# A change to a kernel

A Trainium2 kernel in raw Bass. Each change is traced through the code before it is run; then its result is given, and at the end why.

## The kernel

This version passes the check below. Parts that the changes do not touch are left out, as marked.

~~~python
from contextlib import ExitStack
import concourse.bass as bass
from concourse import mybir
F32 = mybir.dt.float32
F32R = mybir.dt.float32r
BF16 = mybir.dt.bfloat16
I32 = mybir.dt.int32
ALU = mybir.AluOpType
ACT = mybir.ActivationFunctionType
AX = mybir.AxisListType
P = 128
D = 512
C = D // P
BATCH, SEQ = 8, 1024
TILES = BATCH * SEQ // P
PER_BATCH = SEQ // P
KINDS, SCALES = 5, 3
ROWS = BATCH + KINDS + SCALES
PARTS = 3
QUAD = 32
TROWS = PARTS * QUAD
EPS = 1e-5
DEMOD_EPS = 1e-8
CLAMP = 256.0
GAIN = 1.0 / 16.0
UNROLL = 2
FIRST = 4
LAST = TILES - 4
def build(nc, x, x_turned, sel, idx_pw, idx_kj, pw_table, kj_table, mlp_x, mem_w1, noi_w1, res_w1, mlp_w2, mlp_rows, beta_rows,
          int_w1, int_w2, norm_rows, aw, weight_t, affine_t, affine_b, eye, sel_cmp, out):
    with ExitStack() as ctx:
        def sb(name, shape, dt=F32):
            return ctx.enter_context(nc.sbuf_tensor(name, shape, dt))
        def sem(name):
            return ctx.enter_context(nc.semaphore(name))
        batch_rows_dram = nc.dram_tensor("batch_rows_dram", (BATCH, 2 * D), F32, kind="Internal").ap()
        wname = ("x", "t", "s", "h", "w2", "l1")
        with ExitStack() as before:
            early_hi = {n: before.enter_context(nc.sbuf_tensor(f"early_hi_{n}", [P, C, D], F32))[:] for n in wname}
            raw_w = {n: before.enter_context(nc.sbuf_tensor(f"raw_{n}", [P, C, D], F32))[:] for n in wname}
        w_hi = {n: sb(f"w_hi_{n}", [P, C, D], F32R) for n in wname}
        w_lo = {n: sb(f"w_lo_{n}", [P, C, D], F32R) for n in wname}
        norm_g = sb("norm_g", [P, 4, D])
        ident = sb("ident", [P, P])
        row_table = sb("row_table", [TROWS, D], BF16)
        cmp = sb("cmp", [TROWS, 1])
        pw_ids = sb("pw_ids", [P, TILES], I32)
        kj_ids = sb("kj_ids", [P, 2, TILES], I32)
        kj_index = sb("kj_index", [P, TILES], I32)
        half = sb("half", [P, 1])
        batch_rows = sb("batch_rows", [P, 2, 2 * D])
        work = sb("work", [P, 22 * D])
        place = [0]
# ... lines 54 to 57 left out
        gb, gk, z = [None, None], [None, None], [None, None]
        gb[0] = carve(2)
        gk[0] = carve(3)
        z[0] = carve(1)
        gk[1], z[1] = carve(3), carve(1)
        gb[1], xb = carve(2), carve(2)
# ... lines 64 to 76 left out
        ve = {n: sb(f"ve_{n}", [P, 2, 1]) for n in "xau"}
        rs = {n: sb(f"rs_{n}", [P, 2, 1]) for n in "xau"}
# ... lines 79 to 81 left out
        wn_in, wr_in, wt_squares = stage[2], stage[3], stage[3]
# ... lines 83 to 86 left out
        mh = sb("mh", [TROWS, D])
        mhT = sb("mhT", [P, C, TROWS])
        rowT = sb("rowT", [P, 6, C, ROWS])
        beta = sb("beta", [QUAD, 4, D])
        style, dcoef = beta[:, 0, :], beta[:, 1, :]
        newton = beta[:, 2, :]
        b1r = beta[0:ROWS, 3, :]
        sqT = mhT[:, :, 0:QUAD]
        soft = sb("soft", [P, 4, 8])
        wsm = soft[:, 3, 0:6]
        pre = ctx.enter_context(nc.psum_tensor("pre", [P, 2, D], F32))
        tb = ctx.enter_context(nc.psum_tensor("tb", [P, 4, D], F32))
        pu = ctx.enter_context(nc.psum_tensor("pu", [P, D], F32))
        py = ctx.enter_context(nc.psum_tensor("py", [P, D], F32))
        table_sum = py[0:ROWS, :]
        ld = {n: sem(f"ld_{n}") for n in (
            "aw", "mx", "mem", "noi", "res", "mlp_b1", "mlp_rest", "beta", "aff", "affb", "m0", "m1", "m2", "ident", "norm",
            "cmp", "ids", "l1", "w_m", "w_n", "w_r", "w_h", "w_t", "w_s", "w_w2")}
# ... lines 105 to 107 left out
        c_var, c_rs, c_ready, c_tr, rowT_c = (sem(n) for n in ("c_var", "c_rs", "c_ready", "c_tr", "rowT_c"))
        styles_mm, styles_ready, styles_sq, sq_tr, sqT_ready = (
            sem(n) for n in ("styles_mm", "styles_ready", "styles_sq", "sq_tr", "sqT_ready"))
        wt_sq, dco_mm, dco_in, dco_root, dco_ready = (sem(n) for n in ("wt_sq", "dco_mm", "dco_in", "dco_root", "dco_ready"))
        style_stored, dcoef_stored = sem("style_stored"), sem("dcoef_stored")
        beta_tr, rowT_b = sem("beta_tr"), sem("rowT_b")
        table_mm = {n: sem(f"table_mm_{n}") for n in "htsmnr"}
        table_ready = sem("table_ready")
        hi_done = {n: sem(f"hi_done_{n}") for n in wname}
        lo_done = {n: sem(f"lo_done_{n}") for n in wname}
        wm_scaled, wn_added, wx_sum = sem("wm_scaled"), sem("wn_added"), sem("wx_sum")
        dve_step = sem("dve_step")
        half_set, kj_ready = sem("half_set"), sem("kj_ready")
# ... lines 121 to 131 left out
        rstd_ready = {n: sem(f"rstd_ready_{n}") for n in "xau"}
        z_ready, zg_ready, a_ready, zh_ready = sem("z_ready"), sem("zg_ready"), sem("a_ready"), sem("zh_ready")
        t_ready, s_ready, h_ready = sem("t_ready"), sem("s_ready"), sem("h_ready")
# ... lines 135 to 141 left out
        def at_least(eng, s, n):
            if not isinstance(n, int) or n > 0:
                eng.wait_ge(s, n)
        def loaded(eng, sems, t, u):
            eng.wait_ge(sems[u], (t - u) * 8 + 16)
        def apart(eng):
            eng.wait_ge(ld["ident"], 16)
        def value(eng, n):
            return n if isinstance(n, int) else eng.to_reg(n)
        def batch_of(t):
            return t // PER_BATCH
# ... lines 153 to 157 left out
        def iterate(eng, body, between=None):
            for i in range(FIRST):
                body(i, i % 2)
                if i == 0 and between:
                    between()
            with eng.Fori(FIRST, LAST, UNROLL) as i:
                for k in range(UNROLL):
                    body(i + k, k)
            for i in range(LAST, TILES + 2):
                body(i, i % 2)
        def has(t):
            return not isinstance(t, int) or 0 <= t < TILES
# ... lines 170 to 187 left out
        def _(sp):
            def put(name, place, source):
                sp.dma_start(place, source).then_inc(ld[name], 16)
            def square(w):
                return w.rearrange("(c p) d -> p c d", p=P)
# ... lines 193 to 195 left out
            put("mem", mlp_w1_in[:, 0:2, :], square(mem_w1))
            put("aw", soft[:, 0, 0:6], aw.rearrange("(a k) -> a k", a=1).to_broadcast([P, 6]))
            put("mlp_b1", mrows[:, 0, :], mlp_rows[:, 0, :])
            put("ident", ident[:], eye)
            put("m0", mlp_w2_in[0], square(mlp_w2[0]))
            put("ids", pw_ids[:], idx_pw)
            put("ids", kj_ids[:], idx_kj)
            sp.dma_start(xt[:, 0, :], x[0:P, :]).then_inc(x_loaded[0], 16)
            put("beta", beta[:], beta_rows)
            put("m1", mlp_w2_in[1], square(mlp_w2[1]))
# ... lines 206 to 219 left out
            def load(t, u):
# ... lines 221 to 225 left out
                at_least(sp, onehot_ready, t - 1)
                sp.dma_start(sel_in[:, u, :], sel[:, bass.ds(t * P, P)]).then_inc(sel_loaded[u], 16)
                apart(sp)
                at_least(sp, lo_ready["x"], t - 1)
                sp.dma_start(xturn[:, u, :, :], x_turned[:, bass.ds(t * P, P)].rearrange("(c p) t -> p c t", p=P)).then_inc(xturn_loaded[u], 16)
            def load_row(b, what, used, arrived):
                apart(sp)
                at_least(sp, used, (b - 1) * PER_BATCH)
                if isinstance(b, int):
                    place = batch_rows[:, b % 2, what * D:(what + 1) * D]
                else:
                    place = batch_rows[:].rearrange("p b d -> p (b d)")[:, bass.ds((b % 2) * (2 * D) + what * D, D)]
                row = batch_rows_dram[bass.ds(b, 1), what * D:(what + 1) * D]
                sp.dma_start(place, row.to_broadcast([P, D])).then_inc(arrived, 16)
            def load_rows(b):
                load_row(b, 0, x1s_ready, style_loaded)
                load_row(b, 1, ys_ready, dcoef_loaded)
            def store(t, u):
                apart(sp)
                sp.wait_ge(out_ready, t + 1)
                sp.dma_start(out[bass.ds(t * P, P), :], yo[:, u, :]).then_inc(out_stored[u], 16)
            load(1, 1)
            put("norm", norm_g[:], norm_rows.rearrange("(a k) d -> a k d", a=1).to_broadcast([P, 4, D]))
            put("l1", raw_w["l1"], square(weight_t))
            put("w_w2", raw_w["w2"], square(int_w2))
            sp.wait_ge(styles_ready, 1)
            sp.dma_start(batch_rows_dram[:, 0:D], style[0:BATCH, :]).then_inc(style_stored, 16)
            sp.wait_ge(style_stored, 16)
            load_row(0, 0, x1s_ready, style_loaded)
            def step(i, u):
                if has(i + 2):
                    load(i + 2, u)
                if has(i - 2):
                    store(i - 2, u)
            for i in range(PER_BATCH):
                if i == 2:
                    sp.wait_ge(dco_ready, 1)
                    sp.dma_start(batch_rows_dram[:, D:2 * D], dcoef[0:BATCH, :]).then_inc(dcoef_stored, 16)
                    sp.wait_ge(dcoef_stored, 16)
                    load_row(0, 1, ys_ready, dcoef_loaded)
                step(i, i % 2)
# ... lines 267 to 277 left out
        def _(pool):
# ... lines 279 to 282 left out
            def gather(t, u):
                at_least(pool, h_ready, t - 1)
                at_least(pool, turned["h"], t - 1)
                count = value(pool, 2 * t + 2)
                nc.gpsimd.tensor_copy(ids_now[:, u:u + 1], pw_ids[:, bass.ds(t, 1)]).then_inc(ids_copied, 1)
                nc.gpsimd.tensor_copy(ids_now[:, 2 + u:3 + u], kj_index[:, bass.ds(t, 1)]).then_inc(ids_copied, 1)
                apart(pool)
                pool.wait_ge(ids_copied, count)
                pool.indirect_dma_start(gb[u].rearrange("p n d -> p (n d)"), None, pw_table,
                                        bass.IndirectOffsetOnAxis(ids_now[:, u:u + 1], 0)).then_inc(gb_loaded[u], 16)
                pool.indirect_dma_start(gk[u].rearrange("p n d -> p (n d)"), None, kj_table,
                                        bass.IndirectOffsetOnAxis(ids_now[:, 2 + u:3 + u], 0)).then_inc(gk_loaded[u], 16)
            def rstd(n, t, u):
                pool.wait_ge(var_ready[n], t + 1)
                nc.gpsimd.tensor_tensor(rs[n][:, u, :], ve[n][:, u, :], half[:], ALU.pow).then_inc(rstd_ready[n], 1)
            def ahead(f, v, between=None):
                rstd("x", f, v)
                if between:
                    between()
                pool.wait_ge(z_ready, f + 1)
                loaded(pool, gb_loaded, f, v)
                nc.gpsimd.tensor_tensor(gb[v][:, 0, :], z[v][:, 0, :], gb[v][:, 0, :], ALU.mult).then_inc(zg_ready, 1)
                pool.wait_ge(zg_ready, f + 1)
                nc.gpsimd.tensor_tensor(gb[v][:, 0, :], gb[v][:, 0, :], gb[v][:, 1, :], ALU.add).then_inc(a_ready, 1)
                rstd("a", f, v)
            def add_be(f, v):
                loaded(pool, x_loaded, f, v)
                at_least(pool, x1_ready, f - 1)
                nc.gpsimd.tensor_tensor(xb[:, v, :], xt[:, v, :], norm_g[:, 1, :], ALU.add).then_inc(xb_ready, 1)
            gather(0, 0)
            def rstd_mlps():
                pool.wait_ge(c_var, 1)
                nc.gpsimd.tensor_tensor(rs["u"][0:TROWS, 0, :], ve["u"][0:TROWS, 0, :], half[0:TROWS, :], ALU.pow).then_inc(c_rs, 1)
            ahead(0, 0, rstd_mlps)
            pool.wait_ge(c_ready, 1)
            pool.wait_ge(styles_ready, 1)
            gather(1, 1)
            pool.wait_ge(ld["norm"], 16)
            add_be(0, 0)
            def low_w2():
                pool.wait_ge(hi_done["w2"], 1)
                nc.gpsimd.tensor_tensor(w_lo["w2"][:], raw_w["w2"], w_hi["w2"][:].bitcast(F32), ALU.subtract).then_inc(lo_done["w2"], 1)
            def body(i, u):
                f, v = i + 1, 1 - u
                if has(f):
                    ahead(f, v)
                if has(i + 2):
                    gather(i + 2, u)
                if has(i - 1):
                    rstd("u", i - 1, v)
                if has(i - 2) and not draining(i):
                    finish(pool, nc.gpsimd, i - 2, u)
                if has(i - 1) and not draining(i):
                    style_in(pool, nc.gpsimd, i - 1, v)
                if has(f):
                    add_be(f, v)
            iterate(pool, body, low_w2)
        @block.scalar
        def _(act):
            act.wait_ge(aw_max, 1)
            nc.scalar.activation(soft[:, 1, 0:6], soft[:, 0, 0:6], ACT.Exp, bias=soft[:, 2, 0:1]).then_inc(aw_exp, 1)
            act.wait_ge(mlp1_add, 1)
            nc.scalar.activation(mh[:], mh[:], ACT.Silu).then_inc(mlp_h, 1)
            def high(n, scale=None):
                nc.scalar.activation(w_hi[n][:], raw_w[n], ACT.Copy, scale=1.0 if scale is None else scale).then_inc(hi_done[n], 1)
            def split(n, bank, t):
                act.wait_ge(turned[n], t + 1)
                at_least(act, mm_done[n], t)
                nc.scalar.activation(lhs_hi[n][:].rearrange("p c t -> p (c t)"), tb[:, bank, :], ACT.Copy).then_inc(hi_ready[n], 1)
            def split_x(t, u):
                loaded(act, xturn_loaded, t, u)
                at_least(act, mm_done["x"], t)
                nc.scalar.activation(lhs_hi["x"][:], xturn[:, u, :, :], ACT.Copy).then_inc(hi_ready["x"], 1)
            split_x(0, 0)
            act.wait_ge(aw_ready, 1)
            act.wait_ge(ld["w_h"], 16)
            high("h", wsm[:, 0:1])
            act.wait_ge(ld["w_t"], 16)
            high("t", wsm[:, 1:2])
            split("t", 1, 0)
            act.wait_ge(ld["w_m"], 16)
            act.wait_ge(mlp2_mm, 3)
            nc.scalar.activation(wx_part, raw_w["x"], ACT.Copy, scale=wsm[:, 2:3]).then_inc(wm_scaled, 1)
            act.wait_ge(ld["w_s"], 16)
            high("s", wsm[:, 5:6])
            act.wait_ge(wx_sum, 1)
            high("x")
            act.wait_ge(ld["l1"], 16)
            high("l1")
            act.wait_ge(ld["w_w2"], 16)
            high("w2")
            act.wait_ge(table_mm["r"], 1)
            nc.scalar.activation(wt_squares, raw_w["l1"], ACT.Square).then_inc(wt_sq, 1)
            def root():
                act.wait_ge(dco_in, 1)
                nc.scalar.activation(newton, dcoef, ACT.Sqrt).then_inc(dco_root, 1)
            def body(i, u):
                if has(i - 1):
                    split("w2", 0, i - 1)
                if has(i):
                    split("s", 1, i)
                if has(i - 2):
                    split("l1", 2, i - 2)
                if has(i):
                    split("h", 3, i)
                if has(i + 1):
                    split_x(i + 1, 1 - u)
                    split("t", 1, i + 1)
                if has(i):
                    act.wait_ge(mm_done["h"], i + 1)
                    at_least(act, turned["w2"], i)
                    nc.scalar.activation(hid[:, 0, :], pre[:, u, :], ACT.Silu).then_inc(hid_ready, 1)
            iterate(act, body, root)
        @block.vector
        def _(dve):
            steps = [0]
            def link(ins):
                steps[0] += 1
                ins.then_inc(dve_step, 1)
                dve.wait_ge(dve_step, steps[0])
            dve.wait_ge(ld["aw"], 16)
            link(nc.vector.tensor_reduce(soft[:, 2, 1:2], soft[:, 0, 0:6], AX.X, ALU.max))
            nc.vector.tensor_scalar(soft[:, 2, 0:1], soft[:, 2, 1:2], -1.0, None, ALU.mult).then_inc(aw_max, 1)
            dve.wait_ge(aw_exp, 1)
            link(nc.vector.tensor_reduce(soft[:, 2, 2:3], soft[:, 1, 0:6], AX.X, ALU.add))
            link(nc.vector.reciprocal(soft[:, 2, 3:4], soft[:, 2, 2:3]))
            nc.vector.tensor_scalar(wsm, soft[:, 1, 0:6], soft[:, 2, 3:4], None, ALU.mult).then_inc(aw_ready, 1)
            dve.wait_ge(ld["ids"], 32)
            nc.vector.scalar_tensor_tensor(out=kj_index[:], in0=kj_ids[:, 0, :], scalar=float(SCALES), in1=kj_ids[:, 1, :],
                                           op0=ALU.mult, op1=ALU.add).then_inc(kj_ready, 1)
            nc.vector.memset(row_table[:], 0.0)
            link(nc.vector.memset(rowT[:], 0.0))
            dve.wait_ge(mlp1_mm, 1)
            dve.wait_ge(ld["mlp_b1"], 16)
            nc.vector.tensor_tensor(mh[:], tb[0:TROWS, 3, :], mrows[:, 0, :], ALU.add).then_inc(mlp1_add, 1)
            dve.wait_ge(h_tr, 1)
            nc.vector.tensor_copy(mhT[:].rearrange("p c r -> p (c r)"), tb[:, 0, 0:C * TROWS]).then_inc(hT_ready, 1)
            def moments(n, src, t, u):
                count = value(dve, t + 1)
                nc.vector.bn_stats(raw[n][:, u, :], src).then_inc(stats[n], 1)
                apart(dve)
                dve.wait_ge(stats[n], count)
                nc.vector.bn_aggr(mv[n][:, u, :], raw[n][:, u, :]).then_inc(meanvar[n], 1)
                dve.wait_ge(meanvar[n], t + 1)
                nc.vector.tensor_scalar(ve[n][:, u, :], mv[n][:, u, 1:2], EPS, None, ALU.add).then_inc(var_ready[n], 1)
            def low_part(n, bank, t):
                dve.wait_ge(hi_ready[n], t + 1)
                nc.vector.tensor_tensor(lhs_lo[n][:].rearrange("p c t -> p (c t)"), tb[:, bank, :],
                                        lhs_hi[n][:].rearrange("p c t -> p (c t)").bitcast(F32), ALU.subtract).then_inc(lo_ready[n], 1)
            def low_x(t, u):
                dve.wait_ge(hi_ready["x"], t + 1)
                nc.vector.tensor_tensor(lhs_lo["x"][:], xturn[:, u, :, :], lhs_hi["x"][:].bitcast(F32), ALU.subtract).then_inc(lo_ready["x"], 1)
            def normal(f, v):
                dve.wait_ge(rstd_ready["x"], f + 1)
                at_least(dve, zg_ready, f - 1)
                at_least(dve, s_ready, f - 1)
                nc.vector.tensor_scalar(z[v][:, 0, :], xt[:, v, :], mv["x"][:, v, 0:1], rs["x"][:, v, :],
                                        ALU.subtract, ALU.mult).then_inc(z_ready, 1)
            def gated(f, v):
                dve.wait_ge(z_ready, f + 1)
                loaded(dve, gk_loaded, f, v)
                nc.vector.tensor_tensor(gk[v][:, 1, :], z[v][:, 0, :], gk[v][:, 1, :], ALU.mult).then_inc(t_ready, 1)
                nc.vector.tensor_tensor(gk[v][:, 2, :], z[v][:, 0, :], gk[v][:, 2, :], ALU.mult).then_inc(s_ready, 1)
                loaded(dve, sel_loaded, f, v)
                at_least(dve, mm_done["h"], f - 1)
                nc.vector.tensor_scalar(onehot[:, v, :], sel_in[:, v, :], cmp[:, 0:1], None, ALU.is_equal).then_inc(onehot_ready, 1)
            def second_normal(f, v):
                dve.wait_ge(rstd_ready["a"], f + 1)
                nc.vector.tensor_scalar(gb[v][:, 0, :], gb[v][:, 0, :], mv["a"][:, v, 0:1], rs["a"][:, v, :],
                                        ALU.subtract, ALU.mult).then_inc(zh_ready, 1)
                dve.wait_ge(zh_ready, f + 1)
                nc.vector.tensor_tensor(gk[v][:, 0, :], gb[v][:, 0, :], gk[v][:, 0, :], ALU.mult).then_inc(h_ready, 1)
            loaded(dve, x_loaded, 0, 0)
            moments("x", xt[:, 0, :], 0, 0)
# ... lines 457 to 459 left out
            for k, unit in enumerate((0, 1, 5)):
                src = tb[:, 2, k * C * ROWS:(k + 1) * C * ROWS].rearrange("p (c r) -> p c r", c=C)
                nc.vector.tensor_scalar(rowT[:, unit, :, :], src, wsm[:, unit:unit + 1], None, ALU.mult).then_inc(rowT_b, 1)
            dve.wait_ge(mlp2_mm, 3)
            dve.wait_ge(ld["mlp_rest"], 16)
            link(nc.vector.tensor_tensor(mh[:], tb[0:TROWS, 3, :], mrows[:, 1, :], ALU.add))
            link(nc.vector.bn_stats(raw["u"][0:TROWS, 0, :], mh[:]))
            link(nc.vector.bn_aggr(mv["u"][0:TROWS, 0, :], raw["u"][0:TROWS, 0, :]))
            nc.vector.tensor_scalar(ve["u"][0:TROWS, 0, :], mv["u"][0:TROWS, 0, 1:2], EPS, None, ALU.add).then_inc(c_var, 1)
            dve.wait_ge(c_rs, 1)
            link(nc.vector.tensor_scalar(mh[:], mh[:], mv["u"][0:TROWS, 0, 0:1], rs["u"][0:TROWS, 0, :], ALU.subtract, ALU.mult))
            link(nc.vector.tensor_tensor(mh[:], mh[:], mrows[:, 2, :], ALU.mult))
            nc.vector.tensor_tensor(mh[:], mh[:], mrows[:, 3, :], ALU.add).then_inc(c_ready, 1)
            dve.wait_ge(ld["cmp"], 16)
            gated(0, 0)
            low_x(0, 0)
            dve.wait_ge(a_ready, 1)
            moments("a", gb[0][:, 0, :], 0, 0)
            second_normal(0, 0)
            flat = "p c d -> p (c d)"
            def low(n, scale):
                dve.wait_ge(hi_done[n], 1)
                nc.vector.scalar_tensor_tensor(out=w_lo[n][:].rearrange(flat), in0=raw_w[n].rearrange(flat), scalar=scale,
                                               in1=w_hi[n][:].bitcast(F32).rearrange(flat), op0=ALU.mult, op1=ALU.subtract).then_inc(lo_done[n], 1)
            dve.wait_ge(table_mm["h"], 1)
            low("h", wsm[:, 0:1])
            dve.wait_ge(c_tr, 1)
            for m in range(3):
                src = tb[:, 3, 0:C * TROWS].rearrange("p (c r) -> p c r", c=C)[:, :, QUAD * m:QUAD * m + BATCH]
                nc.vector.tensor_scalar(rowT[:, 2 + m, :, 0:BATCH], src, wsm[:, 2 + m:3 + m], None, ALU.mult).then_inc(rowT_c, 1)
            dve.wait_ge(styles_mm, 1)
            dve.wait_ge(ld["affb"], 16)
            nc.vector.scalar_tensor_tensor(out=style, in0=tb[0:QUAD, 2, :], scalar=GAIN, in1=affb,
                                           op0=ALU.mult, op1=ALU.add).then_inc(styles_ready, 1)
            dve.wait_ge(styles_ready, 1)
            nc.vector.tensor_tensor(dcoef, style, style, ALU.mult).then_inc(styles_sq, 1)
            dve.wait_ge(ld["w_n"], 16)
            dve.wait_ge(wm_scaled, 1)
            nc.vector.scalar_tensor_tensor(out=wx_part.rearrange(flat), in0=wn_in.rearrange(flat), scalar=wsm[:, 3:4],
                                           in1=wx_part.rearrange(flat), op0=ALU.mult, op1=ALU.add).then_inc(wn_added, 1)
            dve.wait_ge(table_mm["t"], 1)
            low("t", wsm[:, 1:2])
            dve.wait_ge(sq_tr, 1)
            nc.vector.tensor_copy(sqT, tb[:, 0, 0:C * QUAD].rearrange("p (c r) -> p c r", c=C)).then_inc(sqT_ready, 1)
            dve.wait_ge(ld["w_r"], 16)
            dve.wait_ge(wn_added, 1)
            dve.wait_ge(table_mm["m"], 1)
            nc.vector.scalar_tensor_tensor(out=raw_w["x"].rearrange(flat), in0=wr_in.rearrange(flat), scalar=wsm[:, 4:5],
                                           in1=wx_part.rearrange(flat), op0=ALU.mult, op1=ALU.add).then_inc(wx_sum, 1)
            low_part("t", 1, 0)
            low("x", 1.0)
            dve.wait_ge(table_mm["s"], 1)
            low("s", wsm[:, 5:6])
            dve.wait_ge(table_mm["r"], 1)
            link(nc.vector.tensor_tensor(b1r, table_sum, b1r, ALU.add))
            for k in range(PARTS):
                part = row_table[QUAD * k:QUAD * k + ROWS, :]
                if k + 1 == PARTS:
                    nc.vector.tensor_copy(part, b1r).then_inc(table_ready, 1)
                else:
                    link(nc.vector.tensor_copy(part, b1r))
                    link(nc.vector.tensor_copy(mh[0:ROWS, :], part))
                    link(nc.vector.tensor_tensor(b1r, b1r, mh[0:ROWS, :], ALU.subtract))
            dve.wait_ge(ld["norm"], 16)
            def low_l1():
                dve.wait_ge(wt_sq, 1)
                low("l1", 1.0)
            def demod_in():
                low_l1()
                dve.wait_ge(dco_mm, 1)
                nc.vector.tensor_scalar(dcoef, py[0:QUAD, :], DEMOD_EPS, None, ALU.add).then_inc(dco_in, 1)
            def demod_out():
                dve.wait_ge(dco_root, 1)
                r, q = newton, mh[0:QUAD, :]
                link(nc.vector.reciprocal(r, r))
                link(nc.vector.tensor_tensor(q, r, r, ALU.mult))
                link(nc.vector.tensor_tensor(q, q, dcoef, ALU.mult))
                link(nc.vector.tensor_scalar(q, q, -0.5, 1.5, ALU.mult, ALU.add))
                nc.vector.tensor_tensor(dcoef, q, r, ALU.mult).then_inc(dco_ready, 1)
            def body(i, u):
                f, v = i + 1, 1 - u
                if has(f):
                    loaded(dve, x_loaded, f, v)
                    moments("x", xt[:, v, :], f, v)
                if has(i - 1):
                    low_part("w2", 0, i - 1)
                if has(f):
                    normal(f, v)
                if has(i):
                    low_part("s", 1, i)
                if has(f):
                    gated(f, v)
                if has(i - 2):
                    low_part("l1", 2, i - 2)
                if has(i):
                    low_part("h", 3, i)
                if has(f):
                    dve.wait_ge(a_ready, f + 1)
                    moments("a", gb[v][:, 0, :], f, v)
                if has(i - 1):
                    t = i - 1
                    dve.wait_ge(mm_done["w2"], t + 1)
                    at_least(dve, turned["l1"], t)
                    nc.vector.tensor_tensor(vs[:, 0, :], pu[:], norm_g[:, 3, :], ALU.add).then_inc(u_ready, 1)
                    dve.wait_ge(u_ready, t + 1)
                    moments("u", vs[:, 0, :], t, v)
                if has(f):
                    second_normal(f, v)
                if has(i - 1):
                    nc.vector.scalar_tensor_tensor(out=vs[:, 0, :], in0=vs[:, 0, :], scalar=mv["u"][:, v, 0:1], in1=norm_g[:, 0, :],
                                                   op0=ALU.subtract, op1=ALU.mult).then_inc(v_ready, 1)
                    dve.wait_ge(rstd_ready["u"], t + 1)
                    dve.wait_ge(v_ready, t + 1)
                    dve.wait_ge(xb_ready, t + 1)
                    at_least(dve, out_ready, t - 1)
                    nc.vector.scalar_tensor_tensor(out=x1[:, v, :], in0=vs[:, 0, :], scalar=rs["u"][:, v, :], in1=xb[:, v, :],
                                                   op0=ALU.mult, op1=ALU.add).then_inc(x1_ready, 1)
                    if draining(i):
                        style_in(dve, nc.vector, t, v)
                if has(i - 2):
                    t = i - 2
                    dve.wait_ge(mm_done["l1"], t + 1)
                    dve.wait_ge(dcoef_loaded, batch_of(t) * 16 + 16)
                    if not isinstance(t, int) or t >= 2:
                        loaded(dve, out_stored, t - 2, u)
                    nc.vector.tensor_tensor(yo[:, u, :], py[:], batch_slot(t, 1), ALU.mult).then_inc(ys_ready, 1)
                    if draining(i):
                        finish(dve, nc.vector, t, u)
                if has(f):
                    low_x(f, v)
                    low_part("t", 1, f)
                if isinstance(i, int) and i == 1:
                    demod_out()
            iterate(dve, body, demod_in)
        @block.tensor
        def _(pe):
            pe.wait_ge(ld["mx"], 16)
            for m, n, chunks, rows in ((2, "res", (3,), 32), (1, "noi", (2,), 64), (0, "mem", (0, 1), P)):
                pe.wait_ge(ld[n], 16)
                for c in chunks:
                    last = pe.matmul(tb[QUAD * m:QUAD * (m + 1), 3, :], mx[0:rows, c, :], mlp_w1_in[0:rows, c, :],
                                     start=c == chunks[0], stop=c == chunks[-1])
            last.then_inc(mlp1_mm, 1)
            pe.wait_ge(ld["ident"], 16)
            pe.wait_ge(mlp_h, 1)
            for c in range(C):
                last = pe.transpose(tb[:, 0, c * TROWS:(c + 1) * TROWS], mh[:, c * P:(c + 1) * P], ident[0:TROWS, 0:TROWS])
            last.then_inc(h_tr, 1)
            def turn(n, bank, src):
                for c in range(C):
                    last = pe.transpose(tb[:, bank, c * P:(c + 1) * P], src[:, c * P:(c + 1) * P], ident[:])
                last.then_inc(turned[n], 1)
# ... lines 612 to 619 left out
            for k in range(3):
                for c in range(C):
                    at = (k * C + c) * ROWS
                    last = pe.transpose(tb[:, 2, at:at + ROWS], beta[0:ROWS, k, c * P:(c + 1) * P], ident[0:ROWS, 0:ROWS])
            last.then_inc(beta_tr, 1)
            def table(n, unit, w, first=False, last_one=False):
                pe.wait_ge(ld[f"w_{n}"], 16)
                for c in range(C):
                    last = pe.matmul(table_sum, rowT[:, unit, c, :], w[:, c, :],
                                     start=first and c == 0, stop=last_one and c == C - 1)
                last.then_inc(table_mm[n], 1)
            pe.wait_ge(rowT_b, 3)
            table("h", 0, raw_w["h"], first=True)
            pe.wait_ge(t_ready, 1)
            turn("t", 1, gk[0][:, 1, :])
            pe.wait_ge(ld["aff"], 16)
            for c in range(2):
                last = pe.matmul(tb[0:QUAD, 2, :], mx[:, c, :], aff_raw[:, c, :], start=c == 0, stop=c == 1)
            last.then_inc(styles_mm, 1)
            pe.wait_ge(c_ready, 1)
            for c in range(C):
                last = pe.transpose(tb[:, 3, c * TROWS:(c + 1) * TROWS], mh[:, c * P:(c + 1) * P], ident[0:TROWS, 0:TROWS])
            last.then_inc(c_tr, 1)
            table("t", 1, raw_w["t"])
            pe.wait_ge(rowT_c, 3)
            table("m", 2, raw_w["x"])
            pe.wait_ge(styles_sq, 1)
            for c in range(C):
                last = pe.transpose(tb[:, 0, c * QUAD:(c + 1) * QUAD], dcoef[:, c * P:(c + 1) * P], ident[0:QUAD, 0:QUAD])
            last.then_inc(sq_tr, 1)
            table("s", 5, raw_w["s"])
            table("n", 3, wn_in)
            table("r", 4, wr_in, last_one=True)
            def demod():
                pe.wait_ge(sqT_ready, 1)
                pe.wait_ge(wt_sq, 1)
                for c in range(C):
                    last = pe.matmul(py[0:QUAD, :], sqT[:, c, :], wt_squares[:, c, :], start=c == 0, stop=c == C - 1)
                last.then_inc(dco_mm, 1)
            def unit(n, t, dst, start, stop):
                if isinstance(t, int) and t == 0:
                    pe.wait_ge(lo_done[n], 1)
                passes = ((lhs_hi, w_hi), (lhs_hi, w_lo), (lhs_lo, w_hi))
                for c in range(C):
# ... lines 664 to 667 left out
            def body(i, u):
                v = 1 - u
                if has(i):
                    at_least(pe, hid_ready, i - 1)
                    pe.wait_ge(lo_ready["x"], i + 1)
                    unit("x", i, pre[:, u, :], True, False)
                if has(i - 1):
                    pe.wait_ge(hid_ready, i)
                    turn("w2", 0, hid[:, 0, :])
                if has(i):
                    pe.wait_ge(s_ready, i + 1)
                    pe.wait_ge(lo_ready["t"], i + 1)
                    turn("s", 1, gk[u][:, 2, :])
                    unit("t", i, pre[:, u, :], False, False)
                if has(i - 2):
                    pe.wait_ge(x1s_ready, i - 1)
                    at_least(pe, lo_ready["l1"], i - 2)
                    turn("l1", 2, vs[:, 0, :])
                if has(i):
                    pe.wait_ge(h_ready, i + 1)
                    at_least(pe, lo_ready["h"], i)
                    turn("h", 3, gk[u][:, 0, :])
                if has(i - 1):
                    pe.wait_ge(lo_ready["w2"], i)
                    at_least(pe, u_ready, i - 1)
                    unit("w2", i - 1, pu[:], True, True)
                if has(i - 2):
                    pe.wait_ge(lo_ready["l1"], i - 1)
                    if isinstance(i, int) and i == 2:
                        pe.wait_ge(dco_in, 1)
                    at_least(pe, ys_ready, i - 2)
                    unit("l1", i - 2, py[:], True, True)
                if has(i):
                    pe.wait_ge(lo_ready["s"], i + 1)
                    unit("s", i, pre[:, u, :], False, False)
                if has(i + 1):
                    pe.wait_ge(t_ready, i + 2)
                    turn("t", 1, gk[v][:, 1, :])
                if has(i):
                    pe.wait_ge(onehot_ready, i + 1)
                    if isinstance(i, int) and i == 0:
                        pe.wait_ge(table_ready, 1)
                    pe.matmul(pre[:, u, :], onehot[:, u, :], row_table[:], start=False, stop=False)
                    pe.wait_ge(lo_ready["h"], i + 1)
                    unit("h", i, pre[:, u, :], False, True)
            iterate(pe, body, demod)
def kernel(**inputs):
# ... lines 715 to 720 left out
    def by_tile(ids):
        return ids.reshape(TILES, P).T
    kinds, scales = a["itok_BxS_0_4"], a["mask_BxS_ik0"]
    sel = np.full((TROWS, BATCH * SEQ), -1, np.int32)
    cmp = np.zeros((TROWS, 1), f32)
# ... lines 726 to 737 left out
        for k, row in enumerate(("b1", "b2", "g", "be")):
            mlp_rows[QUAD * m:QUAD * (m + 1), k] = g[f"{n}_{row}"]
    beta = np.zeros((QUAD, 4, D), f32)
# ... lines 741 to 744 left out
    arrays = {
# ... lines 746 to 748 left out
        "idx_pw": by_tile(a["itok_BxS_0_999"]),
        "idx_kj": np.stack([by_tile(kinds), by_tile(scales)], 1),
        "pw_table": np.concatenate([g["pw_g"], g["pw_b"]], 1),
        "kj_table": np.concatenate([np.repeat(g["cp_g"], SCALES, 0), np.repeat(g["tm_g"], SCALES, 0),
                                    np.tile(g["ms_g"], (KINDS, 1))], 1),
# ... lines 754 to 765 left out
    args = [nc.dram_tensor(k, v.shape, mybir.dt.from_np(v.dtype), kind="ExternalInput").ap() for k, v in arrays.items()]
    args.append(nc.dram_tensor("out", (BATCH * SEQ, D), F32, kind="ExternalOutput").ap())
# ... lines 768 to 771 left out
~~~

## The check

Each version is built for the chip and then run in the instruction-level simulator with its race detector on. The run must end, and the outputs must be finite and agree with the reference within bounds. A version can fail by a data race, a semaphore race, a deadlock, NaN or inf, wrong values, a read of memory that it has not written, or a refusal by the build. The simulator fills memory that was never written with NaN and refuses most reads of bytes that still belong to an earlier tile.

## Change 1, to the kernel above

~~~diff
--- before.py
+++ after.py
@@ -16,6 +16,7 @@
 PER_BATCH = SEQ // P
 KINDS, SCALES = 5, 3
 ROWS = BATCH + KINDS + SCALES
+SPREAD = BATCH * D // P
 PARTS = 3
 QUAD = 32
 TROWS = PARTS * QUAD
@@ -33,7 +34,8 @@
             return ctx.enter_context(nc.sbuf_tensor(name, shape, dt))
         def sem(name):
             return ctx.enter_context(nc.semaphore(name))
-        batch_rows_dram = nc.dram_tensor("batch_rows_dram", (BATCH, 2 * D), F32, kind="Internal").ap()
+        style_dram, sums_dram, dcoef_dram = (
+            nc.dram_tensor(n, (BATCH, D), F32, kind="Internal").ap() for n in ("style_dram", "sums_dram", "dcoef_dram"))
         wname = ("x", "t", "s", "h", "w2", "l1")
         with ExitStack() as before:
             early_hi = {n: before.enter_context(nc.sbuf_tensor(f"early_hi_{n}", [P, C, D], F32))[:] for n in wname}
@@ -47,7 +49,8 @@
         pw_ids = sb("pw_ids", [P, TILES], I32)
         kj_ids = sb("kj_ids", [P, 2, TILES], I32)
         kj_index = sb("kj_index", [P, TILES], I32)
-        half = sb("half", [P, 1])
+        half = sb("half", [P, SPREAD])
+        spread = sb("spread", [P, SPREAD])
         batch_rows = sb("batch_rows", [P, 2, 2 * D])
         work = sb("work", [P, 22 * D])
         place = [0]
@@ -88,8 +91,7 @@
         mhT = sb("mhT", [P, C, TROWS])
         rowT = sb("rowT", [P, 6, C, ROWS])
         beta = sb("beta", [QUAD, 4, D])
-        style, dcoef = beta[:, 0, :], beta[:, 1, :]
-        newton = beta[:, 2, :]
+        style, sums = beta[:, 0, :], beta[:, 1, :]
         b1r = beta[0:ROWS, 3, :]
         sqT = mhT[:, :, 0:QUAD]
         soft = sb("soft", [P, 4, 8])
@@ -108,8 +110,9 @@
         c_var, c_rs, c_ready, c_tr, rowT_c = (sem(n) for n in ("c_var", "c_rs", "c_ready", "c_tr", "rowT_c"))
         styles_mm, styles_ready, styles_sq, sq_tr, sqT_ready = (
             sem(n) for n in ("styles_mm", "styles_ready", "styles_sq", "sq_tr", "sqT_ready"))
-        wt_sq, dco_mm, dco_in, dco_root, dco_ready = (sem(n) for n in ("wt_sq", "dco_mm", "dco_in", "dco_root", "dco_ready"))
-        style_stored, dcoef_stored = sem("style_stored"), sem("dcoef_stored")
+        wt_sq, dco_mm, dco_in, dco_ready = (sem(n) for n in ("wt_sq", "dco_mm", "dco_in", "dco_ready"))
+        style_stored, sums_stored, sums_spread, dcoef_stored = (
+            sem(n) for n in ("style_stored", "sums_stored", "sums_spread", "dcoef_stored"))
         beta_tr, rowT_b = sem("beta_tr"), sem("rowT_b")
         table_mm = {n: sem(f"table_mm_{n}") for n in "htsmnr"}
         table_ready = sem("table_ready")
@@ -196,10 +199,10 @@
             put("mem", mlp_w1_in[:, 0:2, :], square(mem_w1))
             put("aw", soft[:, 0, 0:6], aw.rearrange("(a k) -> a k", a=1).to_broadcast([P, 6]))
             put("mlp_b1", mrows[:, 0, :], mlp_rows[:, 0, :])
+            put("ids", pw_ids[:], idx_pw)
+            put("ids", kj_ids[:], idx_kj)
             put("ident", ident[:], eye)
             put("m0", mlp_w2_in[0], square(mlp_w2[0]))
-            put("ids", pw_ids[:], idx_pw)
-            put("ids", kj_ids[:], idx_kj)
             sp.dma_start(xt[:, 0, :], x[0:P, :]).then_inc(x_loaded[0], 16)
             put("beta", beta[:], beta_rows)
             put("m1", mlp_w2_in[1], square(mlp_w2[1]))
@@ -235,7 +238,7 @@
                     place = batch_rows[:, b % 2, what * D:(what + 1) * D]
                 else:
                     place = batch_rows[:].rearrange("p b d -> p (b d)")[:, bass.ds((b % 2) * (2 * D) + what * D, D)]
-                row = batch_rows_dram[bass.ds(b, 1), what * D:(what + 1) * D]
+                row = (style_dram, dcoef_dram)[what][bass.ds(b, 1), :]
                 sp.dma_start(place, row.to_broadcast([P, D])).then_inc(arrived, 16)
             def load_rows(b):
                 load_row(b, 0, x1s_ready, style_loaded)
@@ -249,7 +252,7 @@
             put("l1", raw_w["l1"], square(weight_t))
             put("w_w2", raw_w["w2"], square(int_w2))
             sp.wait_ge(styles_ready, 1)
-            sp.dma_start(batch_rows_dram[:, 0:D], style[0:BATCH, :]).then_inc(style_stored, 16)
+            sp.dma_start(style_dram, style[0:BATCH, :]).then_inc(style_stored, 16)
             sp.wait_ge(style_stored, 16)
             load_row(0, 0, x1s_ready, style_loaded)
             def step(i, u):
@@ -259,8 +262,12 @@
                     store(i - 2, u)
             for i in range(PER_BATCH):
                 if i == 2:
+                    sp.wait_ge(dco_in, 1)
+                    sp.dma_start(sums_dram, sums[0:BATCH, :]).then_inc(sums_stored, 16)
+                    sp.wait_ge(sums_stored, 16)
+                    sp.dma_start(spread[:], sums_dram.rearrange("b (k e) -> (b k) e", e=SPREAD)).then_inc(sums_spread, 16)
                     sp.wait_ge(dco_ready, 1)
-                    sp.dma_start(batch_rows_dram[:, D:2 * D], dcoef[0:BATCH, :]).then_inc(dcoef_stored, 16)
+                    sp.dma_start(dcoef_dram.rearrange("b (k e) -> (b k) e", e=SPREAD), spread[:]).then_inc(dcoef_stored, 16)
                     sp.wait_ge(dcoef_stored, 16)
                     load_row(0, 1, ys_ready, dcoef_loaded)
                 step(i, i % 2)
@@ -294,7 +301,7 @@
                                         bass.IndirectOffsetOnAxis(ids_now[:, 2 + u:3 + u], 0)).then_inc(gk_loaded[u], 16)
             def rstd(n, t, u):
                 pool.wait_ge(var_ready[n], t + 1)
-                nc.gpsimd.tensor_tensor(rs[n][:, u, :], ve[n][:, u, :], half[:], ALU.pow).then_inc(rstd_ready[n], 1)
+                nc.gpsimd.tensor_tensor(rs[n][:, u, :], ve[n][:, u, :], half[:, 0:1], ALU.pow).then_inc(rstd_ready[n], 1)
             def ahead(f, v, between=None):
                 rstd("x", f, v)
                 if between:
@@ -309,19 +316,25 @@
                 loaded(pool, x_loaded, f, v)
                 at_least(pool, x1_ready, f - 1)
                 nc.gpsimd.tensor_tensor(xb[:, v, :], xt[:, v, :], norm_g[:, 1, :], ALU.add).then_inc(xb_ready, 1)
+            def low_pool(n, scale):
+                nc.gpsimd.scalar_tensor_tensor(out=w_lo[n][:].rearrange("p c d -> p (c d)"), in0=raw_w[n].rearrange("p c d -> p (c d)"), scalar=scale,
+                                               in1=w_hi[n][:].bitcast(F32).rearrange("p c d -> p (c d)"), op0=ALU.mult, op1=ALU.subtract).then_inc(lo_done[n], 1)
             gather(0, 0)
             def rstd_mlps():
                 pool.wait_ge(c_var, 1)
-                nc.gpsimd.tensor_tensor(rs["u"][0:TROWS, 0, :], ve["u"][0:TROWS, 0, :], half[0:TROWS, :], ALU.pow).then_inc(c_rs, 1)
+                nc.gpsimd.tensor_tensor(rs["u"][0:TROWS, 0, :], ve["u"][0:TROWS, 0, :], half[0:TROWS, 0:1], ALU.pow).then_inc(c_rs, 1)
             ahead(0, 0, rstd_mlps)
             pool.wait_ge(c_ready, 1)
             pool.wait_ge(styles_ready, 1)
             gather(1, 1)
-            pool.wait_ge(ld["norm"], 16)
-            add_be(0, 0)
-            def low_w2():
+            pool.wait_ge(hi_done["s"], 1)
+            pool.wait_ge(table_mm["s"], 1)
+            low_pool("s", wsm[:, 5:6])
+            def between():
                 pool.wait_ge(hi_done["w2"], 1)
                 nc.gpsimd.tensor_tensor(w_lo["w2"][:], raw_w["w2"], w_hi["w2"][:].bitcast(F32), ALU.subtract).then_inc(lo_done["w2"], 1)
+                pool.wait_ge(ld["norm"], 16)
+                add_be(0, 0)
             def body(i, u):
                 f, v = i + 1, 1 - u
                 if has(f):
@@ -336,7 +349,10 @@
                     style_in(pool, nc.gpsimd, i - 1, v)
                 if has(f):
                     add_be(f, v)
-            iterate(pool, body, low_w2)
+                if isinstance(i, int) and i == 1:
+                    pool.wait_ge(sums_spread, 16)
+                    nc.gpsimd.tensor_tensor(spread[:], spread[:], half[:], ALU.pow).then_inc(dco_ready, 1)
+            iterate(pool, body, between)
         @block.scalar
         def _(act):
             act.wait_ge(aw_max, 1)
@@ -359,23 +375,20 @@
             high("h", wsm[:, 0:1])
             act.wait_ge(ld["w_t"], 16)
             high("t", wsm[:, 1:2])
-            split("t", 1, 0)
             act.wait_ge(ld["w_m"], 16)
             act.wait_ge(mlp2_mm, 3)
             nc.scalar.activation(wx_part, raw_w["x"], ACT.Copy, scale=wsm[:, 2:3]).then_inc(wm_scaled, 1)
+            act.wait_ge(wx_sum, 1)
+            high("x")
             act.wait_ge(ld["w_s"], 16)
             high("s", wsm[:, 5:6])
-            act.wait_ge(wx_sum, 1)
-            high("x")
+            split("t", 1, 0)
             act.wait_ge(ld["l1"], 16)
             high("l1")
             act.wait_ge(ld["w_w2"], 16)
             high("w2")
             act.wait_ge(table_mm["r"], 1)
             nc.scalar.activation(wt_squares, raw_w["l1"], ACT.Square).then_inc(wt_sq, 1)
-            def root():
-                act.wait_ge(dco_in, 1)
-                nc.scalar.activation(newton, dcoef, ACT.Sqrt).then_inc(dco_root, 1)
             def body(i, u):
                 if has(i - 1):
                     split("w2", 0, i - 1)
@@ -392,7 +405,7 @@
                     act.wait_ge(mm_done["h"], i + 1)
                     at_least(act, turned["w2"], i)
                     nc.scalar.activation(hid[:, 0, :], pre[:, u, :], ACT.Silu).then_inc(hid_ready, 1)
-            iterate(act, body, root)
+            iterate(act, body)
         @block.vector
         def _(dve):
             steps = [0]
@@ -407,14 +420,14 @@
             link(nc.vector.tensor_reduce(soft[:, 2, 2:3], soft[:, 1, 0:6], AX.X, ALU.add))
             link(nc.vector.reciprocal(soft[:, 2, 3:4], soft[:, 2, 2:3]))
             nc.vector.tensor_scalar(wsm, soft[:, 1, 0:6], soft[:, 2, 3:4], None, ALU.mult).then_inc(aw_ready, 1)
-            dve.wait_ge(ld["ids"], 32)
-            nc.vector.scalar_tensor_tensor(out=kj_index[:], in0=kj_ids[:, 0, :], scalar=float(SCALES), in1=kj_ids[:, 1, :],
-                                           op0=ALU.mult, op1=ALU.add).then_inc(kj_ready, 1)
             nc.vector.memset(row_table[:], 0.0)
             link(nc.vector.memset(rowT[:], 0.0))
             dve.wait_ge(mlp1_mm, 1)
             dve.wait_ge(ld["mlp_b1"], 16)
             nc.vector.tensor_tensor(mh[:], tb[0:TROWS, 3, :], mrows[:, 0, :], ALU.add).then_inc(mlp1_add, 1)
+            dve.wait_ge(ld["ids"], 32)
+            nc.vector.scalar_tensor_tensor(out=kj_index[:], in0=kj_ids[:, 0, :], scalar=float(SCALES), in1=kj_ids[:, 1, :],
+                                           op0=ALU.mult, op1=ALU.add).then_inc(kj_ready, 1)
             dve.wait_ge(h_tr, 1)
             nc.vector.tensor_copy(mhT[:].rearrange("p c r -> p (c r)"), tb[:, 0, 0:C * TROWS]).then_inc(hT_ready, 1)
             def moments(n, src, t, u):
@@ -438,10 +451,12 @@
                 at_least(dve, s_ready, f - 1)
                 nc.vector.tensor_scalar(z[v][:, 0, :], xt[:, v, :], mv["x"][:, v, 0:1], rs["x"][:, v, :],
                                         ALU.subtract, ALU.mult).then_inc(z_ready, 1)
-            def gated(f, v):
+            def gated(f, v, between=None):
                 dve.wait_ge(z_ready, f + 1)
                 loaded(dve, gk_loaded, f, v)
                 nc.vector.tensor_tensor(gk[v][:, 1, :], z[v][:, 0, :], gk[v][:, 1, :], ALU.mult).then_inc(t_ready, 1)
+                if between:
+                    between()
                 nc.vector.tensor_tensor(gk[v][:, 2, :], z[v][:, 0, :], gk[v][:, 2, :], ALU.mult).then_inc(s_ready, 1)
                 loaded(dve, sel_loaded, f, v)
                 at_least(dve, mm_done["h"], f - 1)
@@ -470,12 +485,6 @@
             link(nc.vector.tensor_scalar(mh[:], mh[:], mv["u"][0:TROWS, 0, 0:1], rs["u"][0:TROWS, 0, :], ALU.subtract, ALU.mult))
             link(nc.vector.tensor_tensor(mh[:], mh[:], mrows[:, 2, :], ALU.mult))
             nc.vector.tensor_tensor(mh[:], mh[:], mrows[:, 3, :], ALU.add).then_inc(c_ready, 1)
-            dve.wait_ge(ld["cmp"], 16)
-            gated(0, 0)
-            low_x(0, 0)
-            dve.wait_ge(a_ready, 1)
-            moments("a", gb[0][:, 0, :], 0, 0)
-            second_normal(0, 0)
             flat = "p c d -> p (c d)"
             def low(n, scale):
                 dve.wait_ge(hi_done[n], 1)
@@ -492,50 +501,47 @@
             nc.vector.scalar_tensor_tensor(out=style, in0=tb[0:QUAD, 2, :], scalar=GAIN, in1=affb,
                                            op0=ALU.mult, op1=ALU.add).then_inc(styles_ready, 1)
             dve.wait_ge(styles_ready, 1)
-            nc.vector.tensor_tensor(dcoef, style, style, ALU.mult).then_inc(styles_sq, 1)
+            nc.vector.tensor_tensor(sums, style, style, ALU.mult).then_inc(styles_sq, 1)
+            dve.wait_ge(table_mm["t"], 1)
+            low("t", wsm[:, 1:2])
             dve.wait_ge(ld["w_n"], 16)
             dve.wait_ge(wm_scaled, 1)
             nc.vector.scalar_tensor_tensor(out=wx_part.rearrange(flat), in0=wn_in.rearrange(flat), scalar=wsm[:, 3:4],
                                            in1=wx_part.rearrange(flat), op0=ALU.mult, op1=ALU.add).then_inc(wn_added, 1)
-            dve.wait_ge(table_mm["t"], 1)
-            low("t", wsm[:, 1:2])
-            dve.wait_ge(sq_tr, 1)
-            nc.vector.tensor_copy(sqT, tb[:, 0, 0:C * QUAD].rearrange("p (c r) -> p c r", c=C)).then_inc(sqT_ready, 1)
             dve.wait_ge(ld["w_r"], 16)
             dve.wait_ge(wn_added, 1)
             dve.wait_ge(table_mm["m"], 1)
             nc.vector.scalar_tensor_tensor(out=raw_w["x"].rearrange(flat), in0=wr_in.rearrange(flat), scalar=wsm[:, 4:5],
                                            in1=wx_part.rearrange(flat), op0=ALU.mult, op1=ALU.add).then_inc(wx_sum, 1)
+            dve.wait_ge(ld["cmp"], 16)
+            gated(0, 0)
+            low_x(0, 0)
+            dve.wait_ge(a_ready, 1)
+            moments("a", gb[0][:, 0, :], 0, 0)
+            low("x", 1.0)
+            second_normal(0, 0)
+            dve.wait_ge(sq_tr, 1)
+            nc.vector.tensor_copy(sqT, tb[:, 0, 0:C * QUAD].rearrange("p (c r) -> p c r", c=C)).then_inc(sqT_ready, 1)
             low_part("t", 1, 0)
-            low("x", 1.0)
-            dve.wait_ge(table_mm["s"], 1)
-            low("s", wsm[:, 5:6])
-            dve.wait_ge(table_mm["r"], 1)
-            link(nc.vector.tensor_tensor(b1r, table_sum, b1r, ALU.add))
-            for k in range(PARTS):
-                part = row_table[QUAD * k:QUAD * k + ROWS, :]
-                if k + 1 == PARTS:
-                    nc.vector.tensor_copy(part, b1r).then_inc(table_ready, 1)
-                else:
-                    link(nc.vector.tensor_copy(part, b1r))
-                    link(nc.vector.tensor_copy(mh[0:ROWS, :], part))
-                    link(nc.vector.tensor_tensor(b1r, b1r, mh[0:ROWS, :], ALU.subtract))
             dve.wait_ge(ld["norm"], 16)
+            def finish_table():
+                dve.wait_ge(table_mm["r"], 1)
+                link(nc.vector.tensor_tensor(b1r, table_sum, b1r, ALU.add))
+                for k in range(PARTS):
+                    part = row_table[QUAD * k:QUAD * k + ROWS, :]
+                    if k + 1 == PARTS:
+                        nc.vector.tensor_copy(part, b1r).then_inc(table_ready, 1)
+                    else:
+                        link(nc.vector.tensor_copy(part, b1r))
+                        link(nc.vector.tensor_copy(mh[0:ROWS, :], part))
+                        link(nc.vector.tensor_tensor(b1r, b1r, mh[0:ROWS, :], ALU.subtract))
             def low_l1():
                 dve.wait_ge(wt_sq, 1)
                 low("l1", 1.0)
             def demod_in():
                 low_l1()
                 dve.wait_ge(dco_mm, 1)
-                nc.vector.tensor_scalar(dcoef, py[0:QUAD, :], DEMOD_EPS, None, ALU.add).then_inc(dco_in, 1)
-            def demod_out():
-                dve.wait_ge(dco_root, 1)
-                r, q = newton, mh[0:QUAD, :]
-                link(nc.vector.reciprocal(r, r))
-                link(nc.vector.tensor_tensor(q, r, r, ALU.mult))
-                link(nc.vector.tensor_tensor(q, q, dcoef, ALU.mult))
-                link(nc.vector.tensor_scalar(q, q, -0.5, 1.5, ALU.mult, ALU.add))
-                nc.vector.tensor_tensor(dcoef, q, r, ALU.mult).then_inc(dco_ready, 1)
+                nc.vector.tensor_scalar(sums, py[0:QUAD, :], DEMOD_EPS, None, ALU.add).then_inc(dco_in, 1)
             def body(i, u):
                 f, v = i + 1, 1 - u
                 if has(f):
@@ -548,7 +554,7 @@
                 if has(i):
                     low_part("s", 1, i)
                 if has(f):
-                    gated(f, v)
+                    gated(f, v, finish_table if isinstance(i, int) and i == 0 else None)
                 if has(i - 2):
                     low_part("l1", 2, i - 2)
                 if has(i):
@@ -588,8 +594,6 @@
                 if has(f):
                     low_x(f, v)
                     low_part("t", 1, f)
-                if isinstance(i, int) and i == 1:
-                    demod_out()
             iterate(dve, body, demod_in)
         @block.tensor
         def _(pe):
@@ -630,25 +634,25 @@
                 last.then_inc(table_mm[n], 1)
             pe.wait_ge(rowT_b, 3)
             table("h", 0, raw_w["h"], first=True)
-            pe.wait_ge(t_ready, 1)
-            turn("t", 1, gk[0][:, 1, :])
+            pe.wait_ge(c_ready, 1)
+            for c in range(C):
+                last = pe.transpose(tb[:, 3, c * TROWS:(c + 1) * TROWS], mh[:, c * P:(c + 1) * P], ident[0:TROWS, 0:TROWS])
+            last.then_inc(c_tr, 1)
             pe.wait_ge(ld["aff"], 16)
             for c in range(2):
                 last = pe.matmul(tb[0:QUAD, 2, :], mx[:, c, :], aff_raw[:, c, :], start=c == 0, stop=c == 1)
             last.then_inc(styles_mm, 1)
-            pe.wait_ge(c_ready, 1)
-            for c in range(C):
-                last = pe.transpose(tb[:, 3, c * TROWS:(c + 1) * TROWS], mh[:, c * P:(c + 1) * P], ident[0:TROWS, 0:TROWS])
-            last.then_inc(c_tr, 1)
             table("t", 1, raw_w["t"])
             pe.wait_ge(rowT_c, 3)
             table("m", 2, raw_w["x"])
+            table("n", 3, wn_in)
             pe.wait_ge(styles_sq, 1)
             for c in range(C):
-                last = pe.transpose(tb[:, 0, c * QUAD:(c + 1) * QUAD], dcoef[:, c * P:(c + 1) * P], ident[0:QUAD, 0:QUAD])
+                last = pe.transpose(tb[:, 0, c * QUAD:(c + 1) * QUAD], sums[:, c * P:(c + 1) * P], ident[0:QUAD, 0:QUAD])
             last.then_inc(sq_tr, 1)
             table("s", 5, raw_w["s"])
-            table("n", 3, wn_in)
+            pe.wait_ge(t_ready, 1)
+            turn("t", 1, gk[0][:, 1, :])
             table("r", 4, wr_in, last_one=True)
             def demod():
                 pe.wait_ge(sqT_ready, 1)
~~~

### Trace

1. The diff, hunk by hunk.
 - `SPREAD = BATCH * D // P` is 8*512/128 = 32.
 - One DRAM buffer becomes `style_dram`, `sums_dram`, `dcoef_dram`, each (8, 512).
 - `half` grows to [128, 32], and `spread` [128, 32] is new.
 - `dcoef`/`newton` go, and `sums` takes `beta[:, 1, :]`.
 - Semaphore `dco_root` goes; `sums_stored` and `sums_spread` arrive.
 - SP: `ids` loads move up, row sources are renamed, and a store/reload of the sums is added at i == 2.
 - Pool: `half[:, 0:1]` in `rstd`, new `low_pool("s")`, `add_be(0, 0)` moved into `between`, and a pow on `spread` in body 1.
 - ACT: `high("x")`, `high("s")`, `split("t")` reordered; `root` removed.
 - DVE: `kj_index` later; `gated(0,0)` and its followers later; `low("t")` earlier; `low("s")` removed; table finish moved into body 0; `demod_out` removed.
 - PE: `c_tr` before the affine matmuls, `table("n")` earlier, `turn("t")` after `table("s")`.

2. Operands of the inverse root. `sums_dram.rearrange("b (k e) -> (b k) e", e=SPREAD)` gives 8*16 = 128 rows of 32, matching `spread[:]`. The pow takes [128,32], [128,32], all in SBUF, as Pool requires. The fill of `half` is in left-out lines; if it names `half[:]` it covers 32 columns. Growth is 124 + 128 bytes per partition, and the full total cannot be formed from the printed lines.

3. Does the sums chain order every access? DVE writes `sums`, inc `dco_in`. SP waits for 1, stores, waits `sums_stored` 16, then reloads. This is the completion wait the Trainium skill's DMA page demands between dependent DMAs. Pool waits `sums_spread` 16, writes `spread`, inc `dco_ready`. SP waits, stores, waits `dcoef_stored` 16, and loads the row. Earlier, `sums` held the squares, and PE transposed them before `sq_tr`. DVE's overwrite follows `dco_mm`, which follows `sqT_ready`, which follows `sq_tr`. Ordered.

4. Can SP's wait at i == 2 deadlock? By then loads 2 and 3 were issued. Pool body 1 needs tiles up to 3, `x1_ready >= 1` and `style_loaded`. DVE sends `dco_in` before body 1, and x1 for tile 0 needs no dcoef. The first multiplication by dcoef is in DVE body 2. No cycle.

5. Preamble cycles. DVE reaches `wx_sum` after `table_mm["m"]`, `wm_scaled`, `w_n`, `w_r`. PE reaches m without `t_ready` now. ACT then does `high("x")` and `high("s")`, after which `split("t")` needs `turned["t"] >= 1`. PE gives that after `table("s")` and `t_ready`, which comes from `gated(0,0)` just after `wx_sum`. Pool sits in `rstd("a", 0, 0)` until `moments("a")`. DVE needed `c_rs`, `z`'s rstd, `a_ready` and the gather of `gk[0]` from Pool by then, all issued before. Every chain ends.

6. `low_pool("s")`. `raw_w` and `w_lo` are allocated one after the other over the same space, so this writes over `raw_w["s"]`. Readers are PE `table("s")` and ACT `high("s")`; Pool waits `table_mm["s"]` and `hi_done["s"]`. `wsm` is ordered through ACT's `aw_ready` wait. PE's first `unit("s")` waits `lo_done["s"]`. The operands are SBUF only. The Trainium skill does not say whether Pool takes this two-operation form, so a small doubt stays.

7. Table finish inside `gated(1, 1)`. DVE incs `t_ready` to 2 first, so PE's `turn("t")` in body 0 can pass; then `finish_table` reads `py` after `table_mm["r"]`. PE waits `table_ready` in body 0, so `demod` writes `py` only afterwards. `mh` was read by PE before `c_tr`, which DVE has awaited. Closed.

8. PSUM banks. Bank 3: `c_ready` follows DVE's read of the MLP sum. Bank 2: the affine matmul follows `rowT_b` 3. Bank 0: the squares are copied out before `sqT_ready`, and `demod` waits for that before `turn("w2")`. Bank 1: `low_part("s",1,0)` and `split("s")` follow turn("s"), which follows `lo_ready["t"] >= 1`. No two engines meet.

9. `add_be(0, 0)` and the counter. `iterate` runs `body(0)`, then `between()`. Pool body 0 has f = 1 and ends with `add_be(1, 1)`, which makes `xb_ready` = 1. Only then come `hi_done["w2"]`, the w2 subtraction, and `add_be(0, 0)`, making it 2. Before the change the order was tile 0 = 1, tile 1 = 2. So count 1 now says that tile 1's sum is ready, not tile 0's.

10. Is DVE hurt? In body 1, t = 0, it waits `xb_ready >= 1`, met by tile 1. It also waits `rstd_ready["u"] >= 1`, which Pool issues in body 1 after `add_be(0, 0)`. That covers the read of `xb[:, 0, :]` only if Pool completions follow program order; the Trainium skill warns that Pool's cores are not ordered against each other, yet an instruction completes when all eight are done, and each core takes its work in sequence. This read is probably covered.

11. Is the source tile hurt? `add_be(0, 0)` reads `xt[:, 0, :]`. SP's step 0 calls `load(2, 0)`, which writes that same slot. SP must be held by a counter saying that tile 0's readers are done. The printed waits in `load` have the form `at_least(sp, onehot_ready, t - 1)`, so t = 2 asks for 1. The lines for `xt` (221 to 225) are left out. `z_ready` covers only DVE's reader. The counter that reports Pool's read of `xt` is `xb_ready`, and asking it for 1 is met by `add_be(1, 1)`. The DMA could then overwrite `xt[:, 0, :]` while Pool has yet to finish `add_be(0, 0)`. A wait on a later event, such as `xb_ready` at 2, would close it; the printed lines show none.

12. Weighing. Demodulation, table, weight splits and PSUM reuse close by named waits. The open place is `add_be(0, 0)` behind `add_be(1, 1)`: the one counter now changes meaning for tile 0, and the reload of `xt` slot 0 is likely released too early. The expected first failure is an unordered DMA write against Pool's read. A left-out wait on a later event would make it pass.

Verdict before the run: it fails with a data race (chance of passing: 30 in 100).

### Result

The version was refused by the build.

~~~text
ValueError: I-449: Engine Pool is invalid for TensorScalarPtr instruction. Must be DVE. A scalar_tensor_tensor runs only on the Vector engine (DVE), and the compiler refuses the program. Use nc.vector.scalar_tensor_tensor
  line 772, in kernel: build(nc, *args)
  line 284, in build: @block.gpsimd
  line 332, in _: low_pool("s", wsm[:, 5:6])
  line 320, in low_pool: nc.gpsimd.scalar_tensor_tensor(out=w_lo[n][:].rearrange("p c d -> p (c d)"), in0=raw_w[n].rearrange("p c d -> p (c d)"), scalar=scale,
~~~

## Trying a fix

The message says that `scalar_tensor_tensor` becomes a TensorScalarPtr instruction, which the build accepts only on DVE. Its trace leads through the call `low_pool("s", wsm[:, 5:6])` to `nc.gpsimd.scalar_tensor_tensor`, both new in the change. Step 6 left this form as a small doubt; no other printed Pool instruction uses it. This repair is to supply `raw_w["s"] * wsm[:, 5:6] - w_hi["s"]` while leaving the subtraction on Pool. `low_w2`'s subtraction is a plain `tensor_tensor`, which the passing kernel already ran there. The scaling fits on ACT, which scales `raw_w["x"]` by the same kind of `ACT.Copy`. It must write F32 into `raw_w["s"]` only after `high("s")` and PE's `table("s")` have read it. A Pool `tensor_scalar` with `wsm` as its scalar could meet the same refusal.

~~~diff
--- before.py
+++ after.py
@@ -120,4 +120,5 @@
         lo_done = {n: sem(f"lo_done_{n}") for n in wname}
         wm_scaled, wn_added, wx_sum = sem("wm_scaled"), sem("wn_added"), sem("wx_sum")
+        ws_scaled = sem("ws_scaled")
         dve_step = sem("dve_step")
         half_set, kj_ready = sem("half_set"), sem("kj_ready")
@@ -317,7 +318,6 @@
                 at_least(pool, x1_ready, f - 1)
                 nc.gpsimd.tensor_tensor(xb[:, v, :], xt[:, v, :], norm_g[:, 1, :], ALU.add).then_inc(xb_ready, 1)
-            def low_pool(n, scale):
-                nc.gpsimd.scalar_tensor_tensor(out=w_lo[n][:].rearrange("p c d -> p (c d)"), in0=raw_w[n].rearrange("p c d -> p (c d)"), scalar=scale,
-                                               in1=w_hi[n][:].bitcast(F32).rearrange("p c d -> p (c d)"), op0=ALU.mult, op1=ALU.subtract).then_inc(lo_done[n], 1)
+            def low_pool(n):
+                nc.gpsimd.tensor_tensor(w_lo[n][:], raw_w[n], w_hi[n][:].bitcast(F32), ALU.subtract).then_inc(lo_done[n], 1)
             gather(0, 0)
             def rstd_mlps():
@@ -329,6 +329,6 @@
             gather(1, 1)
             pool.wait_ge(hi_done["s"], 1)
-            pool.wait_ge(table_mm["s"], 1)
-            low_pool("s", wsm[:, 5:6])
+            pool.wait_ge(ws_scaled, 1)
+            low_pool("s")
             def between():
                 pool.wait_ge(hi_done["w2"], 1)
@@ -383,4 +383,7 @@
             act.wait_ge(ld["w_s"], 16)
             high("s", wsm[:, 5:6])
+            act.wait_ge(hi_done["s"], 1)
+            act.wait_ge(table_mm["s"], 1)
+            nc.scalar.activation(raw_w["s"], raw_w["s"], ACT.Copy, scale=wsm[:, 5:6]).then_inc(ws_scaled, 1)
             split("t", 1, 0)
             act.wait_ge(ld["l1"], 16)
~~~

Pool now issues only a two-input subtraction, and ACT's in-place scaling follows both readers. ACT's new wait for `table_mm["s"]` makes no cycle, since the next `split("t", 1, 0)` already waits for a PE turn after that table. One semaphore is added. The main risk is the fault of steps 9 and 11: `add_be(1, 1)` raises `xb_ready` before `add_be(0, 0)` has read `xt[:, 0, :]`, so the reload of that slot may race. The order is left alone until the run shows it. Chance of passing: 42 in 100.

The patched version failed with a data race.

~~~text
RaceCondition: Single-core race (core 0)
WRITE(xt) without proper synchronization with prior op READ(xt) which is Pool instruction #31, but this WRITE is only synchronized with Pool instructions through #29. The current op is SDMA packets on HWDGE queue of SP (qSPDynamicHW) engines 0,1,2,3,4,5,6,7,8,9,10,11,12,13,14,15 (#34 on engine 0).
Prior Instruction I-477 :  PL TensorTensor wait:S[x_loaded_0]>=16 out=[dt.float32@work_set+6144:[[11264, 128], [1, 512]]] in=[dt.float32@xt_set:[[1024, 128], [1, 512]], dt.float32@norm_g_set+512:[[2048, 128], [1, 512]]] op=AluOpType.add  update:S[xb_ready]++1
Current Instruction I-96 :  SP DMACopy wait:S[xb_ready]>=1 out=[dt.float32@xt_set:[[1024, 128], [1, 512]]] in=[dt.float32@x_in_set+131072:[[512, 128], [1, 512]]] queue=qSPDynamicHW mode=Copy oob_is_err=True cce_op=AluOpType.bypass single_packet=False ant_dge_precooked=True  update:S[x_loaded_0]+=16
~~~

### A second try, on top of the first

The build refusal is gone, and a race that it hid now shows: the one which steps 9 and 11 found. Pool's read is #31, and the DMA is ordered only behind #29. Counted from the code, #29 is `add_be(1, 1)` at the end of Pool's `body(0)`, #30 the w2 subtraction and #31 `add_be(0, 0)`, both in `between`. The DMA is `load(2, 0)` refilling `xt[:, 0, :]`. Its `xb_ready>=1` is met by tile 1's sum, while #31 may still be reading tile 0. The change's move of `add_be(0, 0)` set this off. Tile 0's sum must again make the first increment. Placing it directly ahead of `add_be(1, 1)` in `body(0)` supplies that and keeps it behind `ahead(1, 1)` and `gather(2, 0)`, so most of the intended delay stays. The `ld["norm"]` wait moves along and then also precedes `add_be(1, 1)`.

~~~diff
--- before.py
+++ after.py
@@ -334,6 +334,4 @@
                 pool.wait_ge(hi_done["w2"], 1)
                 nc.gpsimd.tensor_tensor(w_lo["w2"][:], raw_w["w2"], w_hi["w2"][:].bitcast(F32), ALU.subtract).then_inc(lo_done["w2"], 1)
-                pool.wait_ge(ld["norm"], 16)
-                add_be(0, 0)
             def body(i, u):
                 f, v = i + 1, 1 - u
@@ -348,4 +346,7 @@
                 if has(i - 1) and not draining(i):
                     style_in(pool, nc.gpsimd, i - 1, v)
+                if isinstance(i, int) and i == 0:
+                    pool.wait_ge(ld["norm"], 16)
+                    add_be(0, 0)
                 if has(f):
                     add_be(f, v)
~~~

The counts of `xb_ready` again follow the tiles, so the refill of slot 0 waits for tile 0's read, and that of slot 1 for tile 1's. SP was already held until the end of Pool's `body(0)`, and the norm load is issued before `step(0, 0)`, so no new cycle appears. DVE's read of `xb[:, 0, :]` is counted properly too. What remains is a later fault that this race hid, for instance in the sums round trip. Chance of passing: 83 in 100.

The patched version passed the check.

The run confirms both repairs together, though not on a chip. The patch cures both faults; the subtraction for `s` stays on Pool, at the price of an ACT pass. `add_be(0, 0)` no longer stands behind the wait for `hi_done["w2"]`; it now comes ahead of that wait. That the refill of slot 1 waits on `xb_ready` in the same way rests on a left-out line, since the message shows only the wait for slot 0. "Counted from the code" fits only the spacing of #29 to #31, as Pool lines are left out. Nor "must" tile 0 come first: the wait in `load` could be mended.

## Why change 1 failed

The rule that decides the refusal comes from the build: the operation is legal on one engine only, wherever its operands lie. Before the change the low part of `s` was issued by `low` on `nc.vector`, and the only low part on Pool, that of `w2`, was a plain subtraction.

The first repair uncovered a second fault with its own rule: a shared counter reports how many reads have completed, not which tile they belong to. A slot may be refilled on such a count only if the count cannot be reached before the read of that slot's own tile is done. The wait for 1 ahead of the refill of slot 0 meets this when tile 0's sum makes the first increment; a wait for 2 would meet it in the changed order. The old preamble kept that order by issuing the sum of tile 0 before the loop.

On a chip. The build refuses this version, so no program exists and nothing reaches a chip.

The trace in hindsight. Step 6 reached the decisive line and let it go as "a small doubt", and step 12 left that doubt out of its ranking, although a build refusal precedes any race. The last sentence of step 12 is false as well: a left-out wait on a later event would not have made this version pass, because the build refuses it whatever SP waits for. The printed code gave a warning: `scalar_tensor_tensor` appeared only under `nc.vector`.

Steps 9 and 11 found a real fault, but not the first one. Once the build accepted the kernel, the race detector reported the refill of `xt` that they described. The trace had inferred the left-out wait from the counter's use; the message then showed it to be `xb_ready>=1`. The verdict's data race was thus present, behind the refusal.

Step 10's "probably covered" for the read of `xb[:, 0, :]` was not tested alone. In the failing version that cover rested on `rstd_ready["u"]`, raised by a later Pool instruction. In the patched version the count of `xb_ready` itself names tile 0's sum.

To carry over. When a change moves work to Pool, check that Pool accepts that very instruction before tracing its waits: the message limits `scalar_tensor_tensor` to the Vector engine. An open doubt about legality should outrank a possible race, because the build meets it first. When a change reorders instructions that raise one counter, check again what each count means to every waiter.
